# A change to a kernel

A Trainium2 kernel in raw Bass. Each change is traced through the code before it is run; then its result is given, and at the end why.

## The inputs

From the reference program:

~~~python
kernel_name = 'mk_early_fusion_d1_tok_img1024_r4_79979d'
~~~

The reference program's inputs, by name, type and shape:

~~~text
x: float32 [16, 3, 96, 96]
txt: float32 [16, 77, 256]
L0_tok_W: float32 [768, 256]
L0_tok_b: float32 [256]
L0_tok_cls_token: float32 [1, 1, 256]
L0_tok_pos_embedding: float32 [1, 37, 256]
L0_tok_gamma: float32 [256]
L0_tok_beta: float32 [256]
L0_attn_W_dq: float32 [128, 256]
L0_attn_W_uq: float32 [256, 128]
L0_attn_W_dkv: float32 [128, 256]
L0_attn_W_uk: float32 [256, 128]
L0_attn_W_uv: float32 [256, 128]
L0_attn_W_o: float32 [256, 256]
L0_ffn_w_gate: float32 [1024, 256]
L0_ffn_w_up: float32 [1024, 256]
L0_ffn_w_down: float32 [256, 1024]
~~~

## The kernel

This version passes the check below. Parts that the changes do not touch are left out, as marked.

~~~python
from contextlib import ExitStack
import concourse.bass as bass
from concourse import mybir
F32 = mybir.dt.float32
BF16 = mybir.dt.bfloat16
ALU = mybir.AluOpType
ACT = mybir.ActivationFunctionType
AX_X = mybir.AxisListType.X
P = 128
BATCH = 16
PAIRS = BATCH // 2
PATCH = 16
SIDE = 6
NPATCH = SIDE * SIDE
IMG = NPATCH + 1
TXT = 77
T = IMG + TXT
E = 256
EK = E // P
PK = 3 * PATCH * PATCH // P
B_AT = 64
ROWS = B_AT + IMG
HEADS = 16
HS = E // HEADS
LAT = 128
BANKS = 4
HPB = HEADS // BANKS
PARTS = 3
COPIES = 8
SHIFT = P - T
INNER = 1024
IK = INNER // P
HALF = INNER // 2
EPS = 1e-5
TINY = 1e-5
QMAX = 127.0
MAGIC = 1.5 * 2.0 ** 23
NEG = -1e30
def fusion_kernel(nc, patches, txt, tok_w, tok_b, cls, pos, gamma, beta, w_dq, w_uqT, w_dkv, w_uk,
                  w_uv, w_oT, w_gateT, w_upT, w_downT, identity, masks, out):
    with ExitStack() as ctx:
        def sb(name, shape, dt=F32):
            return ctx.enter_context(nc.sbuf_tensor(name, shape, dt))
        def psum(name, shape):
            return ctx.enter_context(nc.psum_tensor(name, shape, F32))
        def sem(name):
            return ctx.enter_context(nc.semaphore(name))
# ... lines 48 to 66 left out
        wg_f = sb("wg_f", [P, EK * INNER])
        wu_f = sb("wu_f", [P, EK * INNER])
        wd_f = sb("wd_f", [P, IK * E])
        wg = sb("wg", [P, EK, INNER], BF16)
        wu = sb("wu", [P, EK, INNER], BF16)
        wd = sb("wd", [P, IK, E], BF16)
        ones = sb("ones", [P, P])
        eps_t = sb("eps_t", [P, 2])
        w_abs = sb("w_abs", [P, 4])
        w_mean = sb("w_mean", [P, 4])
        w_inv = sb("w_inv", [P, 4])
        w_fac = sb("w_fac", [P, 4])
# ... lines 79 to 122 left out
        U_ps = psum("U_ps", [P, 512])
# ... lines 124 to 135 left out
        ld_ffn = sem("ld_ffn")
# ... lines 137 to 148 left out
        wabs = sem("wabs")
        wsum = sem("wsum")
        wscale = sem("wscale")
        wstep = sem("wstep")
        wternary = sem("wternary")
        s_emb_ps = sem("s_emb_ps")
        s_emb = sem("s_emb")
# ... lines 156 to 168 left out
        s_xnT = sem("s_xnT")
        s_qk_ps = sem("s_qk_ps")
        s_parta = sem("s_parta")
        s_rest = sem("s_rest")
# ... lines 173 to 177 left out
        s_v = sem("s_v")
# ... lines 179 to 182 left out
        s_nmT = sem("s_nmT")
# ... lines 184 to 187 left out
        s_y = sem("s_y")
# ... lines 189 to 210 left out
        N_CONST, N_TOK, N_ROW, N_ATTN, N_FFN, N_TXT = 80, 16, 96, 96, 48, 48
        ZERO_ROWS = 2
        def hrow(i, x, a=0, b=T):
            return h[a:b, bass.ds(i * 2 + x, 1), :].rearrange("p o e -> p (o e)")
        block = ctx.enter_context(nc.Block())
        @block.sync
        def _(sp):
            sp.dma_start(pat[:], patches[0]).then_inc(ld_pat, 16)
            sp.dma_start(w_emb[:], tok_w.rearrange("(k p) e -> p k e", p=P)).then_inc(ld_tok, 16)
            sp.dma_start(ident[:], identity).then_inc(ld_const, 16)
            sp.dma_start(dq_sb[:], w_dq).then_inc(ld_attn, 16)
            sp.dma_start(uqT_sb[:], w_uqT).then_inc(ld_attn, 16)
            sp.dma_start(dkv_sb[:], w_dkv).then_inc(ld_attn, 16)
            sp.dma_start(uk_sb[:], w_uk.rearrange("(k p) e -> p k e", p=P)).then_inc(ld_attn, 16)
            sp.dma_start(uv_sb[:], w_uv.rearrange("(k p) e -> p k e", p=P)).then_inc(ld_attn, 16)
            sp.dma_start(oT_sb[:], w_oT.rearrange("(k p) e -> p k e", p=P)).then_inc(ld_attn, 16)
            sp.dma_start(wg_f[:].rearrange("p (k e) -> p k e", k=EK),
                         w_gateT.rearrange("(k p) e -> p k e", p=P)).then_inc(ld_ffn, 16)
            sp.dma_start(wu_f[:].rearrange("p (k e) -> p k e", k=EK),
                         w_upT.rearrange("(k p) e -> p k e", p=P)).then_inc(ld_ffn, 16)
            sp.dma_start(wd_f[:].rearrange("p (k e) -> p k e", k=IK),
                         w_downT.rearrange("(k p) e -> p k e", p=P)).then_inc(ld_ffn, 16)
            def load_patches(i):
                sp.wait_ge(s_emb_ps, i)
                sp.dma_start(pat[:], patches[bass.ds(i, 1)].rearrange("o p k r -> (o p) k r"))\
                    .then_inc(ld_pat, 16)
            def store(i):
                sp.wait_ge(s_res, i * 2 + 1)
                sp.dma_start(out[bass.ds(i * 2, 1)].rearrange("o t e -> (o t) e"), res[0:T, 0])\
                    .then_inc(stored, 16)
                sp.wait_ge(s_res, i * 2 + 2)
                o = out[bass.ds(i * 2 + 1, 1)].rearrange("o t e -> (o t) e")
                sp.dma_start(o[IMG:IMG + B_AT], res[0:B_AT, 1]).then_inc(stored, 16)
                sp.dma_start(o[0:IMG], res[B_AT:ROWS, 1]).then_inc(stored, 16)
                sp.dma_start(o[ROWS:T], res[ROWS:T, 1]).then_inc(stored, 16)
            load_patches(1)
            load_patches(2)
            with sp.Fori(1, PAIRS - 2) as i:
                load_patches(i + 2)
                store(i - 1)
            for i in range(PAIRS - 2, PAIRS + 1):
                store(i - 1)
            sp.wait_ge(stored, PAIRS * 64)
        @block.gpsimd
        def _(pool):
            pool.memset(tokbias[:], 0.0).then_inc(zero_rows, 1)
            pool.memset(posrow[:], 0.0).then_inc(zero_rows, 1)
            pool.memset(nhalf[:], -0.5).then_inc(set_pool, 1)
            pool.memset(ones[:], 1.0).then_inc(set_pool, 1)
            pool.memset(stT[:], 0.0).then_inc(set_pool, 1)
            pool.memset(vone[:], 1.0).then_inc(set_pool, 1)
            pool.memset(eps_t[:], EPS).then_inc(set_pool, 1)
            pool.wait_ge(set_pool, 5)
            def embed(i):
                pool.wait_ge(s_emv, i + 1)
                pool.tensor_tensor(e_ve[0:ROWS], e_mv[0:ROWS, 1:2], eps_t[0:ROWS, 0:1], ALU.add).then_inc(s_eve, 1)
                pool.wait_ge(s_eve, i + 1)
                pool.tensor_tensor(e_rs[0:ROWS], e_ve[0:ROWS], nhalf[0:ROWS, 0:1], ALU.pow).then_inc(s_ers, 1)
            def ln1(i):
                pool.wait_ge(s_amv, i * 2 + 2)
                pool.tensor_tensor(a_ve[0:T], a_mv[0:T, :, 1], eps_t[0:T], ALU.add).then_inc(s_ave, 1)
                pool.wait_ge(s_ave, i + 1)
                pool.tensor_tensor(a_rs[0:T], a_ve[0:T], nhalf[0:T], ALU.pow).then_inc(s_ars, 1)
            def part_c(i, x):
                n = i * 2 + x
                pool.wait_ge(s_partb, n * 2 + 2)
                r = rest[0:T, x].rearrange("p (s h o d) -> p s h o d", s=2, h=HEADS, o=1)
                pool.tensor_tensor(stk[0:T, x, 0, :, 6:8], r[:, 0].broadcast_to([T, HEADS, 2, HS]),
                                   stk[0:T, x, 0, :, 3:4].broadcast_to([T, HEADS, 2, HS]),
                                   ALU.subtract).then_inc(s_partc, 1)
                pool.tensor_tensor(stk[0:T, x, 1, :, 2:6:3], r[:, 1].broadcast_to([T, HEADS, 2, HS]),
                                   stk[0:T, x, 1, :, 1:2].broadcast_to([T, HEADS, 2, HS]),
                                   ALU.subtract).then_inc(s_partc, 1)
            def ln2(i, x):
                pool.wait_ge(s_fmv, i * 2 + x + 1)
                pool.tensor_tensor(f_ve[0:T], f_mv[0:T, 1:2], eps_t[0:T, 0:1], ALU.add).then_inc(s_fve, 1)
                pool.wait_ge(s_fve, i * 2 + x + 1)
                pool.tensor_tensor(f_rs[0:T], f_ve[0:T], nhalf[0:T, 0:1], ALU.pow).then_inc(s_frs, 1)
            def iteration(i):
                ln2(i - 1, 0)
                part_c(i, 0)
                part_c(i, 1)
                ln2(i - 1, 1)
                embed(i + 1)
                ln1(i + 1)
            embed(0)
            ln1(0)
            part_c(0, 0)
            part_c(0, 1)
            embed(1)
            ln1(1)
            with pool.Fori(1, PAIRS - 1) as i:
                iteration(i)
            ln2(PAIRS - 2, 0)
            part_c(PAIRS - 1, 0)
            part_c(PAIRS - 1, 1)
            ln2(PAIRS - 2, 1)
            ln2(PAIRS - 1, 0)
            ln2(PAIRS - 1, 1)
        @block.scalar
        def _(act):
            act.dma_start(ident_h[:], masks[:, 0:P]).then_inc(ld_const, 16)
            act.dma_start(picks[:], masks[:, P:P * (BANKS + 2)].rearrange("p (m t) -> p m t", t=P)).then_inc(ld_const, 16)
            m = masks[:, P * (BANKS + 2):].rearrange("p (x m t) -> p x m t", x=2, t=T)
            act.dma_start(mask_sb[:], m[:, :, 0]).then_inc(ld_const, 16)
            act.dma_start(maxmask[:], m[:, :, 1:]).then_inc(ld_const, 16)
            act.wait_ge(zero_rows, ZERO_ROWS)
# ... lines 318 to 330 left out
            act.activation(w_qkv[:, :, 0:E], G_ps[:].rearrange("p (k e) -> p k e", k=EK), ACT.Copy,
                           scale=HS ** -0.5).then_inc(wq_sb, 1)
            act.copy(wqT[:].rearrange("p k e -> p (k e)"), U_ps[:]).then_inc(wq_sb, 1)
            act.wait_ge(keff_ps, 1)
            act.copy(kv_eff[:], G_ps[:]).then_inc(keff_sb, 1)
            act.wait_ge(wkv_ps, 1)
            act.copy(w_qkv[:, 0, E:3 * E], U_ps[:]).then_inc(wkv_sb, 1)
            act.wait_ge(wkv_ps, 2)
            act.copy(w_qkv[:, 1, E:3 * E], G_ps[:]).then_inc(wkv_sb, 1)
            def evac_xnT(i):
                act.wait_ge(s_xnT_ps, i + 1)
                act.copy(xnT[:].rearrange("p k t -> p (k t)"), M0[:, 0:EK * 2 * T]).then_inc(s_xnT, 1)
            def part_a(i, x):
                act.wait_ge(s_qk_ps, i * 2 + x + 1)
                q = M1[0:T].rearrange("p (s h o d) -> p s h o d", s=2, h=HEADS, o=1)
                act.copy(stk[0:T, x, 0, :, 0:3], q[:, 0].broadcast_to([T, HEADS, 3, HS])).then_inc(s_parta, 1)
                act.copy(stk[0:T, x, 1, :, 0:7:3], q[:, 1].broadcast_to([T, HEADS, 3, HS])).then_inc(s_parta, 1)
            def part_b(i, x):
                act.wait_ge(s_rest, i * 2 + x + 1)
                r = rest[0:T, x].rearrange("p (s h o d) -> p s h o d", s=2, h=HEADS, o=1)
                act.copy(stk[0:T, x, 0, :, 3:6], r[:, 0].broadcast_to([T, HEADS, 3, HS])).then_inc(s_partb, 1)
                act.copy(stk[0:T, x, 1, :, 1:8:3], r[:, 1].broadcast_to([T, HEADS, 3, HS])).then_inc(s_partb, 1)
            def evac_stack(i, x):
                for n in range(4):
                    act.wait_ge(s_stk_ps, (i * 2 + x) * 4 + n + 1)
                    act.copy(stT[:, n % 2, n // 2, 0:8 * T], St_ps[:, n, 0:8 * T]).then_inc(s_stk, 1)
            def evac_max(i, x):
                act.wait_ge(s_nmT_ps, i * 2 + x + 1)
                act.copy(maxmask[0:BANKS * PARTS, x].rearrange("p c t -> p (c t)"),
                         M1_h[0:BANKS * PARTS, 0:HPB * T]).then_inc(s_nmT, 1)
            def evac_v(i):
                act.wait_ge(s_v_ps, i + 1)
                act.copy(vone[0:T, :, :, 0:HS],
                         M0[0:T].rearrange("p (x h d) -> p x h d", x=2, h=HEADS)).then_inc(s_v, 1)
            def exp(i, x):
                for n in range(2):
                    act.wait_ge(s_st_ps, (i * 2 + x) * 2 + n + 1)
                    if not (i is 0 and x == 0):
                        act.wait_ge(s_y_ps, i * 2 + x)
                    act.activation(prob[0:T, 2 * n:2 * n + 2].rearrange("p g c t -> p g (c t)"),
                                   S_ps[0:T, 2 * n:2 * n + 2, 0:4 * T], ACT.Exp).then_inc(s_prob, 1)
            def tanh(i, x, n):
                act.wait_ge(s_gu_ps, (i * 2 + x) * 2 + n + 1)
                act.activation(th[0:T, n], G_ps[0:T], ACT.Tanh, scale=xs[0:T, 2:3]).then_inc(s_th, 1)
            def evac_hT(i, x):
                act.wait_ge(s_hT_ps, i * 2 + x + 1)
                act.copy(hT[:].rearrange("p k t -> p (k t)"), fT_ps[:, 0:IK * T]).then_inc(s_hT, 1)
            def quant(i, x):
                act.wait_ge(s_hs, (i * 2 + x) * 5 + 4)
                act.activation(hq[0:T], hid[0:T], ACT.Copy, scale=hs[0:T, 4:5], bias=MAGIC).then_inc(s_hq, 1)
            evac_xnT(0)
            part_a(0, 0)
            evac_v(0)
            part_b(0, 0)
            part_a(0, 1)
            part_b(0, 1)
            evac_stack(0, 0)
            evac_max(0, 0)
            exp(0, 0)
            evac_stack(0, 1)
            evac_max(0, 1)
            exp(0, 1)
            def ffn(i, x):
                tanh(i, x, 0)
                tanh(i, x, 1)
                quant(i, x)
                evac_hT(i, x)
            def iteration(i):
                evac_xnT(i)
                part_a(i, 0)
                evac_v(i)
                part_b(i, 0)
                part_a(i, 1)
                tanh(i - 1, 0, 0)
                part_b(i, 1)
                tanh(i - 1, 0, 1)
                evac_stack(i, 0)
                quant(i - 1, 0)
                evac_max(i, 0)
                exp(i, 0)
                evac_hT(i - 1, 0)
                evac_stack(i, 1)
                tanh(i - 1, 1, 0)
                evac_max(i, 1)
                tanh(i - 1, 1, 1)
                exp(i, 1)
                quant(i - 1, 1)
                evac_hT(i - 1, 1)
            with act.Fori(1, PAIRS) as i:
                iteration(i)
            ffn(PAIRS - 1, 0)
            ffn(PAIRS - 1, 1)
        @block.vector
        def _(dve):
            dve.wait_ge(ld_row, N_ROW)
            dve.tensor_tensor(tokbias[0:ROWS], tokbias[0:ROWS], posrow[0:ROWS], ALU.add).then_inc(set_dve, 1)
            def embed_stats(i):
                dve.wait_ge(s_emb_ps, i + 1)
                dve.tensor_tensor(emb[0:ROWS], emb_ps[0:ROWS], tokbias[0:ROWS], ALU.add).then_inc(s_emb, 1)
                dve.wait_ge(ld_txt, N_TXT)
                dve.wait_ge(s_emb, i + 1)
                dve.bn_stats(e_st[0:ROWS], emb[0:ROWS]).then_inc(s_est, 1)
                dve.wait_ge(ld_txt, N_TXT)
                dve.wait_ge(s_est, i + 1)
                dve.bn_aggr(e_mv[0:ROWS], e_st[0:ROWS]).then_inc(s_emv, 1)
            def embed_norm(i):
                dve.wait_ge(s_ers, i + 1)
                dve.tensor_scalar(embn[0:ROWS], emb[0:ROWS], e_mv[0:ROWS, 0:1], e_rs[0:ROWS, 0:1],
                                  ALU.subtract, ALU.mult).then_inc(s_embn, 1)
                dve.wait_ge(s_embn, i + 1)
                dve.tensor_tensor(emb[0:ROWS], embn[0:ROWS], gam[0:ROWS], ALU.mult).then_inc(s_embg, 1)
                dve.wait_ge(s_embg, i + 1)
                for x, at in ((0, 0), (1, B_AT)):
                    dve.tensor_tensor(hrow(i, x, at, at + IMG), emb[at:at + IMG], bet[at:at + IMG],
                                      ALU.add).then_inc(s_h[x], 1)
            def ln1_stats(i):
                for x in range(2):
                    dve.wait_ge(ld_txt, N_TXT)
                    dve.wait_ge(s_h[x], i + 1)
                    dve.bn_stats(a_st[0:T, x], hrow(i, x)).then_inc(s_ast[x], 1)
                for x in range(2):
                    dve.wait_ge(ld_txt, N_TXT)
                    dve.wait_ge(s_ast[x], i + 1)
                    dve.bn_aggr(a_mv[0:T, x], a_st[0:T, x]).then_inc(s_amv, 1)
            def ln1_norm(i):
                dve.wait_ge(s_ars, i + 1)
                if i is not 0:
                    dve.wait_ge(s_xnT_ps, i)
                for x in range(2):
                    dve.tensor_scalar(xn[0:T, x], hrow(i, x), a_mv[0:T, x, 0:1], a_rs[0:T, x:x + 1],
                                      ALU.subtract, ALU.mult).then_inc(s_xn, 1)
            def take_rest(i, x):
                n = i * 2 + x
                dve.wait_ge(s_parta, n * 2 + 2)
                dve.tensor_tensor(rest[0:T, x].rearrange("p (s h d) -> p s h d", s=2, h=HEADS),
                                  M1[0:T].rearrange("p (s h d) -> p s h d", s=2, h=HEADS),
                                  stk[0:T, x, :, :, 0], ALU.subtract).then_inc(s_rest, 1)
            def row_max(i, x):
                for j in range(BANKS):
                    dve.wait_ge(s_s_ps, (i * 2 + x) * 4 + j + 1)
                    dve.tensor_reduce(nmax[0:T, j * HPB:(j + 1) * HPB],
                                      S_ps[0:T, j, 0:HPB * T].rearrange("p (c k) -> p c k", c=HPB),
                                      AX_X, ALU.max, negate=True).then_inc(s_nmax, 1)
            def split_max(i, x):
                n = i * 2 + x
                dve.wait_ge(s_nmax, n * 4 + 4)
                whole = nmax[0:T].rearrange("p (j c) -> p j c", j=BANKS)
                left = nmax_r[0:T].rearrange("p (j c) -> p j c", j=BANKS)
                a, b, c = (nmax_p[0:T, :, :, k].rearrange("p c j -> p j c") for k in range(PARTS))
                dve.tensor_copy(a, whole).then_inc(s_nmp, 1)
                dve.wait_ge(s_nmp, n * 4 + 1)
                dve.tensor_tensor(left, whole, a, ALU.subtract).then_inc(s_nmp, 1)
                dve.wait_ge(s_nmp, n * 4 + 2)
                dve.tensor_copy(b, left).then_inc(s_nmp, 1)
                dve.wait_ge(s_nmp, n * 4 + 3)
                dve.tensor_tensor(c, left, b, ALU.subtract).then_inc(s_nmp, 1)
            def attn_out(i, x):
                dve.wait_ge(s_y_ps, i * 2 + x + 1)
                dve.reciprocal(rsum[0:T], Y_ps[0:T, :, HS]).then_inc(s_rsum, 1)
                dve.wait_ge(s_rsum, i * 2 + x + 1)
                dve.tensor_tensor(y[0:T].rearrange("p (h d) -> p h d", h=HEADS), Y_ps[0:T, :, 0:HS],
                                  rsum[0:T].rearrange("p (h o) -> p h o", o=1).broadcast_to([T, HEADS, HS]),
                                  ALU.mult).then_inc(s_y, 1)
                dve.wait_ge(s_y, i * 2 + x + 1)
                dve.tensor_tensor(hrow(i, x), hrow(i, x), y[0:T], ALU.add).then_inc(s_h2, 1)
            def ln2_stats(i, x):
                n = i * 2 + x
                dve.wait_ge(ld_txt, N_TXT)
                dve.wait_ge(s_h2, n + 1)
                dve.bn_stats(f_st[0:T], hrow(i, x)).then_inc(s_fst, 1)
                dve.wait_ge(ld_txt, N_TXT)
                dve.wait_ge(s_fst, n + 1)
                dve.bn_aggr(f_mv[0:T], f_st[0:T]).then_inc(s_fmv, 1)
            def ffn_in(i, x):
                n = i * 2 + x
                dve.wait_ge(s_frs, n + 1)
                dve.tensor_scalar(fx[0:T], hrow(i, x), f_mv[0:T, 0:1], f_rs[0:T, 0:1],
                                  ALU.subtract, ALU.mult).then_inc(s_fx, 1)
                dve.wait_ge(s_fx, n + 1)
                dve.tensor_reduce(xs[0:T, 0:1], fx[0:T], AX_X, ALU.max, apply_absolute_value=True).then_inc(s_xs, 1)
                dve.wait_ge(s_xs, n * 6 + 1)
                dve.tensor_scalar(xs[0:T, 1:2], xs[0:T, 0:1], TINY, None, ALU.max).then_inc(s_xs, 1)
                dve.wait_ge(s_xs, n * 6 + 2)
                dve.reciprocal(xs[0:T, 4:5], xs[0:T, 1:2]).then_inc(s_xs, 1)
                dve.tensor_scalar(xs[0:T, 2:3], xs[0:T, 1:2], w_fac[0:T, 0:1], None, ALU.mult).then_inc(s_xs, 1)
                dve.tensor_scalar(xs[0:T, 3:4], xs[0:T, 1:2], xs[0:T, 1:2], w_fac[0:T, 1:2],
                                  ALU.mult, ALU.mult).then_inc(s_xs, 1)
                dve.wait_ge(s_xs, n * 6 + 3)
                dve.tensor_scalar(xs[0:T, 5:6], xs[0:T, 4:5], QMAX, None, ALU.mult).then_inc(s_xs, 1)
                dve.wait_ge(s_xs, n * 6 + 6)
                dve.tensor_scalar(fq[0:T], fx[0:T], xs[0:T, 5:6], MAGIC, ALU.mult, ALU.add).then_inc(s_fq, 1)
                dve.wait_ge(s_fq, n + 1)
                dve.tensor_scalar(fqb[0:T], fq[0:T], MAGIC, None, ALU.subtract).then_inc(s_fqb, 1)
            def evac_fxT(i, x):
                dve.wait_ge(s_fxT_ps, i * 2 + x + 1)
                dve.tensor_copy(fxT[:].rearrange("p k t -> p (k t)"), fT_ps[:, 0:EK * T]).then_inc(s_fxT, 1)
            def gate_up(i, x, n):
                c = (i * 2 + x) * 2 + n
                dve.wait_ge(s_th, c + 1)
                dve.scalar_tensor_tensor(ga[0:T, n], th[0:T, n], 1.0, G_ps[0:T], ALU.add, ALU.mult).then_inc(s_ga, 1)
                dve.wait_ge(s_ga, c + 1)
                dve.tensor_tensor(hid[0:T, n * HALF:(n + 1) * HALF], ga[0:T, n], U_ps[0:T],
                                  ALU.mult).then_inc(s_hid, 1)
            def hidden_scale(i, x):
                n = i * 2 + x
                dve.wait_ge(s_hid, n * 2 + 2)
                dve.tensor_reduce(hs[0:T, 0:1], hid[0:T], AX_X, ALU.max, apply_absolute_value=True).then_inc(s_hs, 1)
                dve.wait_ge(s_hs, n * 5 + 1)
                dve.tensor_scalar(hs[0:T, 1:2], hs[0:T, 0:1], xs[0:T, 3:4], TINY, ALU.mult, ALU.max).then_inc(s_hs, 1)
                dve.wait_ge(s_hs, n * 5 + 2)
                dve.reciprocal(hs[0:T, 2:3], hs[0:T, 1:2]).then_inc(s_hs, 1)
                dve.wait_ge(s_hs, n * 5 + 3)
                dve.tensor_scalar(hs[0:T, 4:5], hs[0:T, 2:3], xs[0:T, 3:4], QMAX, ALU.mult, ALU.mult).then_inc(s_hs, 1)
                dve.tensor_scalar(hs[0:T, 5:6], hs[0:T, 1:2], w_fac[0:T, 2:3], None, ALU.mult).then_inc(s_hs, 1)
            def hidden_int(i, x):
                n = i * 2 + x
                dve.wait_ge(s_hq, n + 1)
                dve.tensor_scalar(hqb[0:T], hq[0:T], MAGIC, None, ALU.subtract).then_inc(s_hqb, 1)
            def ffn_out(i, x):
                n = i * 2 + x
                dve.wait_ge(s_d_ps, n + 1)
                dve.wait_ge(s_hs, n * 5 + 5)
                if i is not 0:
                    dve.wait_ge(stored, i * 64)
                dve.scalar_tensor_tensor(res[0:T, x], D_ps[0:T], hs[0:T, 5:6], hrow(i, x),
                                         ALU.mult, ALU.add).then_inc(s_res, 1)
            dve.wait_ge(set_dve, 1)
            dve.wait_ge(ld_tok, 3 * 16)
            embed_stats(0)
            embed_norm(0)
            dve.wait_ge(ld_txt, N_TXT)
            ln1_stats(0)
            ln1_norm(0)
            take_rest(0, 0)
            take_rest(0, 1)
            dve.wait_ge(ld_ffn, N_FFN)
            for n, w in enumerate((wg_f, wu_f, wd_f)):
                dve.tensor_reduce(w_abs[:, n:n + 1], w[:], AX_X, ALU.add, apply_absolute_value=True).then_inc(wabs, 1)
            dve.wait_ge(wsum, 1)
            dve.tensor_scalar(w_mean[:, 0:3], U_ps[:, 0:3], 1.0 / (E * INNER), TINY, ALU.mult, ALU.max).then_inc(wscale, 1)
            dve.wait_ge(wscale, 1)
            dve.reciprocal(w_inv[:, 0:3], w_mean[:, 0:3]).then_inc(wscale, 1)
            dve.tensor_scalar(w_fac[:, 0:1], w_mean[:, 0:1], 0.5 / QMAX, None, ALU.mult).then_inc(wscale, 1)
            dve.tensor_scalar(w_fac[:, 1:2], w_mean[:, 0:1], w_mean[:, 1:2], 0.5 / QMAX / QMAX,
                              ALU.mult, ALU.mult).then_inc(wscale, 1)
            dve.tensor_scalar(w_fac[:, 2:3], w_mean[:, 2:3], 1.0 / QMAX, None, ALU.mult).then_inc(wscale, 1)
            def ternary(n, w, wt):
                flat = wt[:].rearrange("p k e -> p (k e)")
                dve.wait_ge(wscale, 5)
                dve.tensor_scalar(w[:], w[:], w_inv[:, n:n + 1], MAGIC, ALU.mult, ALU.add).then_inc(wstep, 1)
                dve.wait_ge(wstep, 2 * n + 1)
                dve.tensor_scalar(flat, w[:], MAGIC, 1.0, ALU.subtract, ALU.min).then_inc(wstep, 1)
                dve.wait_ge(wstep, 2 * n + 2)
                dve.tensor_scalar(flat, flat, -1.0, None, ALU.max).then_inc(wternary, 1)
            ternary(0, wg_f, wg)
            row_max(0, 0)
            split_max(0, 0)
            embed_stats(1)
            ternary(1, wu_f, wu)
            embed_norm(1)
            row_max(0, 1)
            attn_out(0, 0)
            split_max(0, 1)
            ternary(2, wd_f, wd)
            attn_out(0, 1)
            ln2_stats(0, 0)
            ln1_stats(1)
            ln1_norm(1)
            def iteration(i, last=False):
                ffn_in(i - 1, 0)
                take_rest(i, 0)
                evac_fxT(i - 1, 0)
                take_rest(i, 1)
                ln2_stats(i - 1, 1)
                gate_up(i - 1, 0, 0)
                gate_up(i - 1, 0, 1)
                row_max(i, 0)
                split_max(i, 0)
                hidden_scale(i - 1, 0)
                ffn_in(i - 1, 1)
                hidden_int(i - 1, 0)
                if not last:
                    embed_stats(i + 1)
                evac_fxT(i - 1, 1)
                ffn_out(i - 1, 0)
                if not last:
                    embed_norm(i + 1)
                row_max(i, 1)
                split_max(i, 1)
                gate_up(i - 1, 1, 0)
                attn_out(i, 0)
                gate_up(i - 1, 1, 1)
                hidden_scale(i - 1, 1)
                ln2_stats(i, 0)
                if not last:
                    ln1_stats(i + 1)
                hidden_int(i - 1, 1)
                if not last:
                    ln1_norm(i + 1)
                attn_out(i, 1)
                ffn_out(i - 1, 1)
            with dve.Fori(1, PAIRS - 1) as i:
                iteration(i)
            iteration(PAIRS - 1, last=True)
            def ffn(i, x):
                ffn_in(i, x)
                evac_fxT(i, x)
                gate_up(i, x, 0)
                gate_up(i, x, 1)
                hidden_scale(i, x)
                hidden_int(i, x)
                ffn_out(i, x)
            ffn(PAIRS - 1, 0)
            ln2_stats(PAIRS - 1, 1)
            ffn(PAIRS - 1, 1)
        @block.tensor
        def _(pe):
            def transpose_xn(i):
                pe.wait_ge(s_xn, i * 2 + 2)
                if i is not 0:
                    pe.wait_ge(s_y, i * 2)
                for x in range(2):
                    for k in range(EK):
                        mm = pe.transpose(M0[:, (k * 2 + x) * T:(k * 2 + x + 1) * T],
                                          xn[0:T, x, k * P:(k + 1) * P], ident[0:T, 0:T])
                mm.then_inc(s_xnT_ps, 1)
            def project_qk(i, x):
                if x == 0:
                    pe.wait_ge(s_xnT, i + 1)
                    if i is not 0:
                        pe.wait_ge(s_nmT, i * 2)
                else:
                    pe.wait_ge(s_rest, i * 2 + 1)
                for k in range(EK):
                    mm = pe.matmul(M1[0:T], xnT[:, k, x * T:(x + 1) * T], w_qkv[:, k, 0:2 * E],
                                   start=k == 0, stop=k == EK - 1)
                mm.then_inc(s_qk_ps, 1)
            def project_v(i):
                for x in range(2):
                    for k in range(EK):
                        mm = pe.matmul(M0[0:T, x * E:(x + 1) * E], xnT[:, k, x * T:(x + 1) * T],
                                       w_qkv[:, k, 2 * E:3 * E], start=k == 0, stop=k == EK - 1)
                mm.then_inc(s_v_ps, 1)
            def stack(i, x):
                n = i * 2 + x
                pe.wait_ge(s_partc, n * 2 + 2)
                for m in range(4):
                    if m % 2 == 0 and not (i is 0 and x == 0):
                        pe.wait_ge(s_prob, n * 2 - 1 + m // 2)
                    for hd in range(8):
                        mm = pe.transpose(St_ps[:, m, hd * T:(hd + 1) * T],
                                          stk[0:T, x, m % 2, m // 2 * 8 + hd].rearrange("p g d -> p (g d)"),
                                          ident_h[0:T, 0:T])
                    mm.then_inc(s_stk_ps, 1)
            def scores(i, x):
                for j in range(BANKS):
                    if j % 2 == 0:
                        pe.wait_ge(s_stk, (i * 2 + x) * 4 + j + 2)
                    pe.matmul(S_ps[:, j, 0:HPB * T], picks[:, BANKS],
                              mask_sb[:, x:x + 1].broadcast_to([P, HPB, T]), start=True, stop=False)
                    for c in range(HPB):
                        at = (j % 2 * HPB + c) * T
                        mm = pe.matmul(S_ps[:, j, c * T:(c + 1) * T], stT[:, 0, j // 2, at:at + P], stT[:, 1, j // 2, at:at + T],
                                       start=False, stop=c == HPB - 1)
                    mm.then_inc(s_s_ps, 1)
            def scores_T(i, x):
                for j in range(BANKS):
                    pe.wait_ge(s_nmax, (i * 2 + x) * 4 + j + 1)
                    for c in range(HPB):
                        at = (j % 2 * HPB + c) * T
                        pe.matmul(S_ps[:, j, c * T:(c + 1) * T], stT[:, 1, j // 2, at:at + P], stT[:, 0, j // 2, at:at + T],
                                  start=c == 0, stop=False)
            def transpose_max(i, x):
                pe.wait_ge(s_nmp, (i * 2 + x) * 4 + 4)
                for c in range(HPB):
                    mm = pe.transpose(M1_h[0:BANKS * PARTS, c * T:(c + 1) * T],
                                      nmax_p[0:T, c].rearrange("p j k -> p (j k)"), ident_h[0:T, 0:T])
                mm.then_inc(s_nmT_ps, 1)
            def add_max_mask(i, x):
                pe.wait_ge(s_nmT, i * 2 + x + 1)
                for j in range(BANKS):
                    mm = pe.matmul(S_ps[:, j, 0:HPB * T], picks[:, j],
                                   maxmask[:, x].rearrange("p c t -> p (c t)"), start=False, stop=True)
                    if j % 2:
                        mm.then_inc(s_st_ps, 1)
            def values(i, x):
                pe.wait_ge(s_prob, (i * 2 + x) * 2 + 2)
                pe.wait_ge(s_v, i + 1)
                if x == 1:
                    pe.wait_ge(s_y, i * 2 + 1)
                for hd in range(HEADS):
                    mm = pe.matmul(Y_ps[0:T, hd], prob[0:T, hd // HPB, hd % HPB], vone[0:T, x, hd],
                                   start=True, stop=True)
                mm.then_inc(s_y_ps, 1)
            def embed(i):
                pe.wait_ge(ld_pat, (i + 1) * 16)
                for k in range(PK):
                    mm = pe.matmul(emb_ps[0:ROWS], pat[:, k], w_emb[:, k], start=k == 0, stop=k == PK - 1)
                mm.then_inc(s_emb_ps, 1)
            def transpose_fx(i, x):
                n = i * 2 + x
                pe.wait_ge(s_fqb, n + 1)
                if not (i is 0 and x == 0):
                    pe.wait_ge(s_hT, n)
                for k in range(EK):
                    mm = pe.transpose(fT_ps[:, k * T:(k + 1) * T], fqb[0:T, k * P:(k + 1) * P], ident_h[0:T, 0:T])
                mm.then_inc(s_fxT_ps, 1)
            def gate_up(i, x, n):
                c = (i * 2 + x) * 2 + n
                if n == 0:
                    pe.wait_ge(s_fxT, i * 2 + x + 1)
                    if not (i is 0 and x == 0):
                        pe.wait_ge(s_res, i * 2 + x)
                else:
                    pe.wait_ge(s_hid, c)
                for ps, w in ((G_ps, wg), (U_ps, wu)):
                    for k in range(EK):
                        mm = pe.matmul(ps[0:T], fxT[:, k], w[:, k, n * HALF:(n + 1) * HALF],
                                       start=k == 0, stop=k == EK - 1)
                mm.then_inc(s_gu_ps, 1)
            def transpose_hid(i, x):
                pe.wait_ge(s_hqb, i * 2 + x + 1)
                for k in range(IK):
                    mm = pe.transpose(fT_ps[:, k * T:(k + 1) * T], hqb[0:T, k * P:(k + 1) * P], ident_h[0:T, 0:T])
                mm.then_inc(s_hT_ps, 1)
            def down(i, x):
                pe.wait_ge(s_hT, i * 2 + x + 1)
                for k in range(IK):
                    mm = pe.matmul(D_ps[0:T], hT[:, k], wd[:, k], start=k == 0, stop=k == IK - 1)
                mm.then_inc(s_d_ps, 1)
# ... lines 761 to 774 left out
            mm.then_inc(keff_ps, 1)
            pe.wait_ge(keff_sb, 1)
            for k, ps in enumerate((U_ps, G_ps)):
                pe.matmul(ps[:], dkv_sb[:, k * P:(k + 1) * P], kv_eff[:], start=True, stop=True).then_inc(wkv_ps, 1)
            pe.wait_ge(set_pool, 5)
            transpose_xn(0)
            pe.wait_ge(s_emb, 1)
            pe.wait_ge(wkv_sb, 2)
            project_qk(0, 0)
            project_v(0)
            project_qk(0, 1)
            stack(0, 0)
            pe.wait_ge(wabs, 3)
            pe.matmul(U_ps[:, 0:3], ones[:], w_abs[:, 0:3], start=True, stop=True).then_inc(wsum, 1)
            scores(0, 0)
            scores_T(0, 0)
            pe.wait_ge(s_rest, 2)
            transpose_max(0, 0)
            add_max_mask(0, 0)
            embed(1)
            stack(0, 1)
            values(0, 0)
            scores(0, 1)
            scores_T(0, 1)
            pe.wait_ge(s_emb, 2)
            transpose_max(0, 1)
            add_max_mask(0, 1)
            values(0, 1)
            pe.wait_ge(wternary, 3)
            def iteration(i, last=False):
                transpose_xn(i)
                transpose_fx(i - 1, 0)
                project_qk(i, 0)
                project_v(i)
                gate_up(i - 1, 0, 0)
                project_qk(i, 1)
                gate_up(i - 1, 0, 1)
                stack(i, 0)
                scores(i, 0)
                scores_T(i, 0)
                pe.wait_ge(s_rest, i * 2 + 2)
                transpose_max(i, 0)
                add_max_mask(i, 0)
                transpose_hid(i - 1, 0)
                down(i - 1, 0)
                if not last:
                    pe.wait_ge(s_nmT, i * 2 + 1)
                    embed(i + 1)
                transpose_fx(i - 1, 1)
                stack(i, 1)
                gate_up(i - 1, 1, 0)
                scores(i, 1)
                values(i, 0)
                scores_T(i, 1)
                if not last:
                    pe.wait_ge(s_emb, i + 2)
                transpose_max(i, 1)
                gate_up(i - 1, 1, 1)
                add_max_mask(i, 1)
                transpose_hid(i - 1, 1)
                down(i - 1, 1)
                values(i, 1)
            with pe.Fori(1, PAIRS - 1) as i:
                iteration(i)
            iteration(PAIRS - 1, last=True)
            for x in range(2):
                transpose_fx(PAIRS - 1, x)
                gate_up(PAIRS - 1, x, 0)
                gate_up(PAIRS - 1, x, 1)
                transpose_hid(PAIRS - 1, x)
                down(PAIRS - 1, x)
def kernel(x, txt, L0_tok_W, L0_tok_b, L0_tok_cls_token, L0_tok_pos_embedding, L0_tok_gamma, L0_tok_beta,
           L0_attn_W_dq, L0_attn_W_uq, L0_attn_W_dkv, L0_attn_W_uk, L0_attn_W_uv, L0_attn_W_o,
           L0_ffn_w_gate, L0_ffn_w_up, L0_ffn_w_down):
    import ml_dtypes
    import numpy as np
# ... lines 851 to 865 left out
    for n, o in enumerate((order, order_b)):
# ... lines 867 to 869 left out
        masks[SHIFT:P, at + T:at + (1 + HPB) * T] = np.tile(m.T, (1, HPB))
# ... lines 871 to 879 left out
    args = {k: nc.dram_tensor(k, v.shape, mybir.dt.from_np(v.dtype), kind="ExternalInput").ap()
            for k, v in arrays.items()}
    out = nc.dram_tensor("out", (BATCH, T, E), F32, kind="ExternalOutput").ap()
# ... lines 883 to 886 left out
~~~

## The check

Each version is built for the chip and then run in the instruction-level simulator with its race detector on. The run must end, and the outputs must be finite and agree with the reference within bounds. A version can fail by a data race, a semaphore race, a deadlock, NaN or inf, wrong values, a read of memory that it has not written, or a refusal by the build. The simulator fills memory that was never written with NaN and refuses most reads of bytes that still belong to an earlier tile.

## Change 1, to the kernel above

~~~diff
--- before.py
+++ after.py
@@ -286,26 +286,21 @@
                 pool.tensor_tensor(f_ve[0:T], f_mv[0:T, 1:2], eps_t[0:T, 0:1], ALU.add).then_inc(s_fve, 1)
                 pool.wait_ge(s_fve, i * 2 + x + 1)
                 pool.tensor_tensor(f_rs[0:T], f_ve[0:T], nhalf[0:T, 0:1], ALU.pow).then_inc(s_frs, 1)
-            def iteration(i):
-                ln2(i - 1, 0)
+            def iteration(i, last=False):
                 part_c(i, 0)
                 part_c(i, 1)
-                ln2(i - 1, 1)
-                embed(i + 1)
-                ln1(i + 1)
+                if i is not 0:
+                    ln2(i - 1, 1)
+                if not last:
+                    embed(i + 1)
+                    ln1(i + 1)
+                ln2(i, 0)
             embed(0)
             ln1(0)
-            part_c(0, 0)
-            part_c(0, 1)
-            embed(1)
-            ln1(1)
+            iteration(0)
             with pool.Fori(1, PAIRS - 1) as i:
                 iteration(i)
-            ln2(PAIRS - 2, 0)
-            part_c(PAIRS - 1, 0)
-            part_c(PAIRS - 1, 1)
-            ln2(PAIRS - 2, 1)
-            ln2(PAIRS - 1, 0)
+            iteration(PAIRS - 1, last=True)
             ln2(PAIRS - 1, 1)
         @block.scalar
         def _(act):
@@ -378,48 +373,46 @@
             def quant(i, x):
                 act.wait_ge(s_hs, (i * 2 + x) * 5 + 4)
                 act.activation(hq[0:T], hid[0:T], ACT.Copy, scale=hs[0:T, 4:5], bias=MAGIC).then_inc(s_hq, 1)
+            def iteration(i, last=False):
+                ffn = i is not 0
+                part_b(i, 0)
+                part_a(i, 1)
+                if ffn:
+                    tanh(i - 1, 0, 0)
+                evac_v(i)
+                part_b(i, 1)
+                evac_stack(i, 0)
+                if ffn:
+                    tanh(i - 1, 0, 1)
+                    quant(i - 1, 0)
+                evac_max(i, 0)
+                exp(i, 0)
+                if ffn:
+                    evac_hT(i - 1, 0)
+                evac_stack(i, 1)
+                if not last:
+                    evac_xnT(i + 1)
+                if ffn:
+                    tanh(i - 1, 1, 0)
+                    tanh(i - 1, 1, 1)
+                evac_max(i, 1)
+                exp(i, 1)
+                if ffn:
+                    quant(i - 1, 1)
+                    evac_hT(i - 1, 1)
+                if not last:
+                    part_a(i + 1, 0)
             evac_xnT(0)
             part_a(0, 0)
-            evac_v(0)
-            part_b(0, 0)
-            part_a(0, 1)
-            part_b(0, 1)
-            evac_stack(0, 0)
-            evac_max(0, 0)
-            exp(0, 0)
-            evac_stack(0, 1)
-            evac_max(0, 1)
-            exp(0, 1)
-            def ffn(i, x):
-                tanh(i, x, 0)
-                tanh(i, x, 1)
-                quant(i, x)
-                evac_hT(i, x)
-            def iteration(i):
-                evac_xnT(i)
-                part_a(i, 0)
-                evac_v(i)
-                part_b(i, 0)
-                part_a(i, 1)
-                tanh(i - 1, 0, 0)
-                part_b(i, 1)
-                tanh(i - 1, 0, 1)
-                evac_stack(i, 0)
-                quant(i - 1, 0)
-                evac_max(i, 0)
-                exp(i, 0)
-                evac_hT(i - 1, 0)
-                evac_stack(i, 1)
-                tanh(i - 1, 1, 0)
-                evac_max(i, 1)
-                tanh(i - 1, 1, 1)
-                exp(i, 1)
-                quant(i - 1, 1)
-                evac_hT(i - 1, 1)
-            with act.Fori(1, PAIRS) as i:
+            iteration(0)
+            with act.Fori(1, PAIRS - 1) as i:
                 iteration(i)
-            ffn(PAIRS - 1, 0)
-            ffn(PAIRS - 1, 1)
+            iteration(PAIRS - 1, last=True)
+            for x in range(2):
+                tanh(PAIRS - 1, x, 0)
+                tanh(PAIRS - 1, x, 1)
+                quant(PAIRS - 1, x)
+                evac_hT(PAIRS - 1, x)
         @block.vector
         def _(dve):
             dve.wait_ge(ld_row, N_ROW)
@@ -562,18 +555,18 @@
             ln1_stats(0)
             ln1_norm(0)
             take_rest(0, 0)
-            take_rest(0, 1)
-            dve.wait_ge(ld_ffn, N_FFN)
-            for n, w in enumerate((wg_f, wu_f, wd_f)):
-                dve.tensor_reduce(w_abs[:, n:n + 1], w[:], AX_X, ALU.add, apply_absolute_value=True).then_inc(wabs, 1)
-            dve.wait_ge(wsum, 1)
-            dve.tensor_scalar(w_mean[:, 0:3], U_ps[:, 0:3], 1.0 / (E * INNER), TINY, ALU.mult, ALU.max).then_inc(wscale, 1)
-            dve.wait_ge(wscale, 1)
-            dve.reciprocal(w_inv[:, 0:3], w_mean[:, 0:3]).then_inc(wscale, 1)
-            dve.tensor_scalar(w_fac[:, 0:1], w_mean[:, 0:1], 0.5 / QMAX, None, ALU.mult).then_inc(wscale, 1)
-            dve.tensor_scalar(w_fac[:, 1:2], w_mean[:, 0:1], w_mean[:, 1:2], 0.5 / QMAX / QMAX,
-                              ALU.mult, ALU.mult).then_inc(wscale, 1)
-            dve.tensor_scalar(w_fac[:, 2:3], w_mean[:, 2:3], 1.0 / QMAX, None, ALU.mult).then_inc(wscale, 1)
+            def weight_scales():
+                dve.wait_ge(ld_ffn, N_FFN)
+                for n, w in enumerate((wg_f, wu_f, wd_f)):
+                    dve.tensor_reduce(w_abs[:, n:n + 1], w[:], AX_X, ALU.add, apply_absolute_value=True).then_inc(wabs, 1)
+                dve.wait_ge(wsum, 1)
+                dve.tensor_scalar(w_mean[:, 0:3], U_ps[:, 0:3], 1.0 / (E * INNER), TINY, ALU.mult, ALU.max).then_inc(wscale, 1)
+                dve.wait_ge(wscale, 1)
+                dve.reciprocal(w_inv[:, 0:3], w_mean[:, 0:3]).then_inc(wscale, 1)
+                dve.tensor_scalar(w_fac[:, 0:1], w_mean[:, 0:1], 0.5 / QMAX, None, ALU.mult).then_inc(wscale, 1)
+                dve.tensor_scalar(w_fac[:, 1:2], w_mean[:, 0:1], w_mean[:, 1:2], 0.5 / QMAX / QMAX,
+                                  ALU.mult, ALU.mult).then_inc(wscale, 1)
+                dve.tensor_scalar(w_fac[:, 2:3], w_mean[:, 2:3], 1.0 / QMAX, None, ALU.mult).then_inc(wscale, 1)
             def ternary(n, w, wt):
                 flat = wt[:].rearrange("p k e -> p (k e)")
                 dve.wait_ge(wscale, 5)
@@ -582,73 +575,83 @@
                 dve.tensor_scalar(flat, w[:], MAGIC, 1.0, ALU.subtract, ALU.min).then_inc(wstep, 1)
                 dve.wait_ge(wstep, 2 * n + 2)
                 dve.tensor_scalar(flat, flat, -1.0, None, ALU.max).then_inc(wternary, 1)
-            ternary(0, wg_f, wg)
-            row_max(0, 0)
-            split_max(0, 0)
-            embed_stats(1)
-            ternary(1, wu_f, wu)
-            embed_norm(1)
-            row_max(0, 1)
-            attn_out(0, 0)
-            split_max(0, 1)
-            ternary(2, wd_f, wd)
-            attn_out(0, 1)
-            ln2_stats(0, 0)
-            ln1_stats(1)
-            ln1_norm(1)
             def iteration(i, last=False):
-                ffn_in(i - 1, 0)
-                take_rest(i, 0)
-                evac_fxT(i - 1, 0)
+                ffn = i is not 0
+                if ffn:
+                    evac_fxT(i - 1, 0)
                 take_rest(i, 1)
-                ln2_stats(i - 1, 1)
-                gate_up(i - 1, 0, 0)
-                gate_up(i - 1, 0, 1)
+                if ffn:
+                    attn_out(i - 1, 1)
+                    ln2_stats(i - 1, 1)
+                    gate_up(i - 1, 0, 0)
+                    gate_up(i - 1, 0, 1)
+                else:
+                    weight_scales()
+                if not last:
+                    embed_stats(i + 1)
+                if ffn:
+                    hidden_scale(i - 1, 0)
                 row_max(i, 0)
                 split_max(i, 0)
-                hidden_scale(i - 1, 0)
-                ffn_in(i - 1, 1)
-                hidden_int(i - 1, 0)
-                if not last:
-                    embed_stats(i + 1)
-                evac_fxT(i - 1, 1)
-                ffn_out(i - 1, 0)
+                if ffn:
+                    hidden_int(i - 1, 0)
+                    ffn_in(i - 1, 1)
+                else:
+                    ternary(0, wg_f, wg)
                 if not last:
                     embed_norm(i + 1)
+                    ln1_stats(i + 1)
+                if ffn:
+                    evac_fxT(i - 1, 1)
+                    ffn_out(i - 1, 0)
+                else:
+                    ternary(1, wu_f, wu)
+                if not last:
+                    ln1_norm(i + 1)
+                if ffn:
+                    gate_up(i - 1, 1, 0)
                 row_max(i, 1)
                 split_max(i, 1)
-                gate_up(i - 1, 1, 0)
+                if ffn:
+                    gate_up(i - 1, 1, 1)
                 attn_out(i, 0)
-                gate_up(i - 1, 1, 1)
-                hidden_scale(i - 1, 1)
+                if ffn:
+                    hidden_scale(i - 1, 1)
                 ln2_stats(i, 0)
-                if not last:
-                    ln1_stats(i + 1)
-                hidden_int(i - 1, 1)
-                if not last:
-                    ln1_norm(i + 1)
-                attn_out(i, 1)
-                ffn_out(i - 1, 1)
+                if ffn:
+                    hidden_int(i - 1, 1)
+                else:
+                    ternary(2, wd_f, wd)
+                ffn_in(i, 0)
+                if ffn:
+                    ffn_out(i - 1, 1)
+                if not last:
+                    take_rest(i + 1, 0)
+            iteration(0)
             with dve.Fori(1, PAIRS - 1) as i:
                 iteration(i)
             iteration(PAIRS - 1, last=True)
-            def ffn(i, x):
-                ffn_in(i, x)
-                evac_fxT(i, x)
-                gate_up(i, x, 0)
-                gate_up(i, x, 1)
-                hidden_scale(i, x)
-                hidden_int(i, x)
-                ffn_out(i, x)
-            ffn(PAIRS - 1, 0)
+            evac_fxT(PAIRS - 1, 0)
+            attn_out(PAIRS - 1, 1)
             ln2_stats(PAIRS - 1, 1)
-            ffn(PAIRS - 1, 1)
+            gate_up(PAIRS - 1, 0, 0)
+            gate_up(PAIRS - 1, 0, 1)
+            hidden_scale(PAIRS - 1, 0)
+            hidden_int(PAIRS - 1, 0)
+            ffn_in(PAIRS - 1, 1)
+            evac_fxT(PAIRS - 1, 1)
+            ffn_out(PAIRS - 1, 0)
+            gate_up(PAIRS - 1, 1, 0)
+            gate_up(PAIRS - 1, 1, 1)
+            hidden_scale(PAIRS - 1, 1)
+            hidden_int(PAIRS - 1, 1)
+            ffn_out(PAIRS - 1, 1)
         @block.tensor
         def _(pe):
             def transpose_xn(i):
                 pe.wait_ge(s_xn, i * 2 + 2)
                 if i is not 0:
-                    pe.wait_ge(s_y, i * 2)
+                    pe.wait_ge(s_v, i)
                 for x in range(2):
                     for k in range(EK):
                         mm = pe.transpose(M0[:, (k * 2 + x) * T:(k * 2 + x + 1) * T],
@@ -666,6 +669,8 @@
                                    start=k == 0, stop=k == EK - 1)
                 mm.then_inc(s_qk_ps, 1)
             def project_v(i):
+                if i is not 0:
+                    pe.wait_ge(s_y, i * 2)
                 for x in range(2):
                     for k in range(EK):
                         mm = pe.matmul(M0[0:T, x * E:(x + 1) * E], xnT[:, k, x * T:(x + 1) * T],
@@ -713,9 +718,11 @@
                                    maxmask[:, x].rearrange("p c t -> p (c t)"), start=False, stop=True)
                     if j % 2:
                         mm.then_inc(s_st_ps, 1)
-            def values(i, x):
+            def values(i, x, last=False):
                 pe.wait_ge(s_prob, (i * 2 + x) * 2 + 2)
                 pe.wait_ge(s_v, i + 1)
+                if not last:
+                    pe.wait_ge(s_xnT, i + 2)
                 if x == 1:
                     pe.wait_ge(s_y, i * 2 + 1)
                 for hd in range(HEADS):
@@ -781,64 +788,60 @@
             pe.wait_ge(s_emb, 1)
             pe.wait_ge(wkv_sb, 2)
             project_qk(0, 0)
-            project_v(0)
-            project_qk(0, 1)
-            stack(0, 0)
-            pe.wait_ge(wabs, 3)
-            pe.matmul(U_ps[:, 0:3], ones[:], w_abs[:, 0:3], start=True, stop=True).then_inc(wsum, 1)
-            scores(0, 0)
-            scores_T(0, 0)
-            pe.wait_ge(s_rest, 2)
-            transpose_max(0, 0)
-            add_max_mask(0, 0)
-            embed(1)
-            stack(0, 1)
-            values(0, 0)
-            scores(0, 1)
-            scores_T(0, 1)
-            pe.wait_ge(s_emb, 2)
-            transpose_max(0, 1)
-            add_max_mask(0, 1)
-            values(0, 1)
-            pe.wait_ge(wternary, 3)
             def iteration(i, last=False):
-                transpose_xn(i)
-                transpose_fx(i - 1, 0)
-                project_qk(i, 0)
+                ffn = i is not 0
+                project_qk(i, 1)
+                if ffn:
+                    gate_up(i - 1, 0, 0)
                 project_v(i)
-                gate_up(i - 1, 0, 0)
-                project_qk(i, 1)
-                gate_up(i - 1, 0, 1)
                 stack(i, 0)
+                if ffn:
+                    gate_up(i - 1, 0, 1)
+                else:
+                    pe.wait_ge(wabs, 3)
+                    pe.matmul(U_ps[:, 0:3], ones[:], w_abs[:, 0:3], start=True, stop=True).then_inc(wsum, 1)
+                if not last:
+                    pe.wait_ge(s_rest, i * 2 + 2)
+                    embed(i + 1)
                 scores(i, 0)
                 scores_T(i, 0)
-                pe.wait_ge(s_rest, i * 2 + 2)
+                if last:
+                    pe.wait_ge(s_rest, i * 2 + 2)
+                else:
+                    pe.wait_ge(s_emb, i + 2)
                 transpose_max(i, 0)
                 add_max_mask(i, 0)
-                transpose_hid(i - 1, 0)
-                down(i - 1, 0)
-                if not last:
-                    pe.wait_ge(s_nmT, i * 2 + 1)
-                    embed(i + 1)
-                transpose_fx(i - 1, 1)
+                if ffn:
+                    transpose_hid(i - 1, 0)
+                    down(i - 1, 0)
+                    transpose_fx(i - 1, 1)
                 stack(i, 1)
-                gate_up(i - 1, 1, 0)
+                if ffn:
+                    gate_up(i - 1, 1, 0)
+                if not last:
+                    transpose_xn(i + 1)
                 scores(i, 1)
-                values(i, 0)
+                if ffn:
+                    gate_up(i - 1, 1, 1)
+                values(i, 0, last)
                 scores_T(i, 1)
-                if not last:
-                    pe.wait_ge(s_emb, i + 2)
                 transpose_max(i, 1)
-                gate_up(i - 1, 1, 1)
                 add_max_mask(i, 1)
-                transpose_hid(i - 1, 1)
-                down(i - 1, 1)
-                values(i, 1)
+                if ffn:
+                    transpose_hid(i - 1, 1)
+                    down(i - 1, 1)
+                if not last:
+                    project_qk(i + 1, 0)
+                transpose_fx(i, 0)
+                values(i, 1, last)
+            iteration(0)
+            pe.wait_ge(wternary, 3)
             with pe.Fori(1, PAIRS - 1) as i:
                 iteration(i)
             iteration(PAIRS - 1, last=True)
             for x in range(2):
-                transpose_fx(PAIRS - 1, x)
+                if x == 1:
+                    transpose_fx(PAIRS - 1, 1)
                 gate_up(PAIRS - 1, x, 0)
                 gate_up(PAIRS - 1, x, 1)
                 transpose_hid(PAIRS - 1, x)
~~~

### Trace

1. Inventory by hunk.
- Pool: `ln2(i, 0)` moves to the end of its own iteration, `ln2(i - 1, 1)` follows part_c. Touches f_ve, f_rs, s_fmv, s_frs.
- ACT: `evac_xnT(i + 1)` and `part_a(i + 1, 0)` are pulled into iteration i, `evac_v` moves behind part_a(i,1), iteration 0 and the last are peeled.
- DVE: `weight_scales()` becomes a function. `attn_out(i,1)` and `evac_fxT(i,0)` slip to the next iteration; `ffn_in(i,0)` and `take_rest(i+1,0)` come forward. Touches rest, xs, fqb, y, h, f_mv.
- PE: transpose_xn waits `s_v, i` instead of `s_y, i*2`; project_v gains `s_y, i * 2`; values gains `s_xnT, i + 2`. embed(i+1) moves before scores(i,0) behind `s_rest`; project_qk(i+1,0) and transpose_fx(i,0) move to the end of iteration i. Touches M0, M1, fT_ps, emb_ps.

2. M0. The waits imply that Y_ps shares M0 (the declarations are left out). Order on PE in trip i: project_v(i), transpose_xn(i+1), values(i,0), values(i,1).
- project_v(i) overwrites Y(i-1,1): `s_y` 2i needs the 2i-th s_y increment, attn_out(i-1,1). Its Y_ps reads end there.
- transpose_xn(i+1) waits `s_v` i+1, so evac_v(i) has read M0.
- values(i,0) waits `s_xnT` i+2, so evac_xnT(i+1) has read M0. values(i,1) waits `s_y` 2i+1.
- Trip 0: s_v 1, s_xnT 2, s_y 1. Last trip: no transpose, and `if not last` drops the s_xnT wait that would never be met (s_xnT ends at PAIRS).
Every M0 writer is covered.

3. xnT in SBUF: can evac_xnT(i+1) overwrite it under project_v(i) or project_qk(i,1)? It waits s_xnT_ps i+2, incremented by a transpose issued after both; the Trainium skill states that matmuls complete in program order. vone: evac_v(i) waits s_v_ps i+1, from project_v(i), later on PE than values(i-1,1). xn: ln1_norm(i+1) waits s_xnT_ps i+1, so transpose_xn(i) has read it.

4. M1, which the waits imply also holds emb_ps and M1_h. Trip i:
- project_qk(i,1) waits s_rest 2i+1; take_rest itself waits s_parta 2n+2, so the ACT reads are over as well.
- embed(i+1) waits s_rest 2i+2, after both readers of qk(i,1).
- transpose_max(i,0) follows `s_emb` i+2; embed_stats(i+1) has read the bank. In the last trip it follows s_rest instead.
- transpose_max(i,1) follows add_max_mask(i,0), which waited s_nmT 2i+1.
- project_qk(i+1,0) waits s_nmT 2i+2.
For i=0: s_rest 2, s_emb 2, s_nmT 1, then 2. No gap.

5. stk and rest. Does part_a(i+1,0), at the end of ACT trip i, overwrite stk[.,0] in use? ACT has passed evac_stack(i,0), whose s_stk_ps follows stack(i,0), which follows s_partc for (i,0). take_rest(i+1,0) overwrites rest[.,0] after s_parta of that part_a, so part_b(i,0) and part_c(i,0) are finished.

6. FFN scratch.
- xs: ffn_in(i,0) follows gate_up(i-1,1,1), which waited s_th, and hidden_scale(i-1,1). The later ffn_out(i-1,1) reads hs, not xs.
- fqb: ffn_in(i-1,1) follows evac_fxT(i-1,0), which proves transpose_fx(i-1,0) done; ffn_in(i,0) follows evac_fxT(i-1,1).
- fxT: evac_fxT(i,0) follows all gate_up(i-1,1,*).
- hs: ffn_out(i-1,0) precedes hidden_scale(i-1,1). hqb: hidden_int(i-1,1) follows ffn_out(i-1,0), which waited s_d_ps, later than transpose_hid.
- f_mv and f_rs: ln2_stats(i-1,1) follows ffn_in(i-1,0); ln2_stats(i,0) follows ffn_in(i-1,1). The s_fmv order stays (0,0),(0,1),(1,0), matching `i * 2 + x + 1` on Pool.

7. fT_ps. transpose_fx(i,0) waits s_hT 2i, so evac_hT(i-1,1) has read it. Is D_ps(i-1,1), still unread by ffn_out(i-1,1), overwritten? The earlier order put transpose_fx(i-1,1) before ffn_out(i-1,0) too, so their bytes used are disjoint. A shared bank would let this PE write meet the DVE read of D_ps, since ffn_out now follows ffn_in(i,0) with no wait between. Whether they share is in left-out declarations; the printed lines show no such overlap. In trip 0, the use of U_ps for wsum ends before s_fqb, since w_mean is read earlier on DVE, and ACT reads were covered by `wkv_sb` 2.

8. Deadlock, trip 0.
- PE: qk(0,1) needs take_rest(0,0), placed before iteration(0) on DVE. DVE take_rest(0,1) needs part_a(0,1), after part_b(0,0) on ACT.
- weight_scales waits wsum; PE gives it after stack(0,0) (s_partc from Pool, after ACT part_b) and wabs 3.
- embed(1), scores(0,0), row_max, split_max, then ternary(0), embed_norm(1) (Pool embed(1) follows part_c), ln1_norm(1).
- transpose_xn(1), evac_xnT(1) after evac_stack(0,1), values(0,0), attn_out(0,0), Pool ln2(0,0) after ln1(1), ffn_in(0,0).
- project_qk(1,0) precedes transpose_fx(0,0) on PE, and part_a(1,0) then frees take_rest(1,0). values(0,1) needs s_prob 4. wternary 3 precedes ffn_in on DVE. This completes.

9. Deadlock, middle trip.
- PE gate_up(i-1,0,0) needs s_fxT (first on DVE) and s_res 2(i-1), from ffn_out(i-2,1) at the end of the previous DVE trip. ACT tanh precedes evac_v(i); project_v(i) needs attn_out(i-1,1), which needs values(i-1,1), last of PE trip i-1.
- DVE embed_stats(i+1) needs embed(i+1), after gate_up(i-1,0,1) and s_rest. hidden_scale then frees quant, which precedes evac_max(i,0) on ACT.
- hidden_int frees transpose_hid; evac_hT(i-1,0) frees transpose_fx(i-1,1); evac_fxT and ffn_out(i-1,0) free gate_up(i-1,1,0).
- ln1_norm precedes DVE gate_up(i-1,1,0), matching transpose_xn after PE gate_up. tanh(i-1,1,1) waits PE gate_up after scores(i,1); its s_hid comes before row_max(i,1).
- exp(i,1) needs values(i,0), earlier than add_max_mask(i,1). quant(i-1,1), hidden_int, transpose_hid follow, then evac_hT.
No circle.

10. SP and tail. load(i+1) is issued after store(i-3), whose ffn_out(i-3,1) lies in DVE trip i-2, before embed(i+1) needs it. ffn_out(i-1,0) waits stored (i-1)*64, reached by store(i-2). Tail: PE transposes x=0 inside the last trip and only x=1 afterwards; DVE has evac_fxT(P-1,0), attn_out(P-1,1), ln2_stats(P-1,1), and Pool ends with ln2(P-1,1). Counts match on all four engines.

11. Builder matters. `i + 1` for i=0 gives 1, so `i is not 0` adds the wait as wanted; iteration(0) takes the plain integer. No new operand form or buffer appears.

12. Weighing: no fault was found in the printed lines. The riskiest new access is transpose_xn(i+1) in M0 between V and Y, closed by `pe.wait_ge(s_v, i)` and by `pe.wait_ge(s_xnT, i + 2)`. The remaining doubt is the unseen bank sharing of fT_ps and D_ps. The forecast is a pass.

Verdict before the run: it passes the check (chance of passing: 86 in 100).

### Result

The version passed the check.

## Why change 1 passed

A near version deadlocked:

~~~text
DeadlockException: Deadlock detected!
simulate(): machine quiescent with 45 timeline(s) still parked — deadlock:
  core 0 I-180: parked on SemWait { wait: SyncWait { sync_type: semaphore, id: 143, ant_name: Some("s_partb"), wait_mode: sem_ge_reg, wait_value: None, wait_reg: Some("Pool_tmp_177") }, receive_overhead_ns: 35 }
  core 0 I-1841: parked on SemWait { wait: SyncWait { sync_type: semaphore, id: 176, ant_name: Some("s_hqb"), wait_mode: sem_ge_reg, wait_value: None, wait_reg: Some("PE_tmp_1690") }, receive_overhead_ns: 29 }
~~~

From that version to this one:

~~~diff
--- before.py
+++ after.py
@@ -811,8 +811,7 @@
                     pe.wait_ge(s_emb, i + 2)
                 transpose_max(i, 0)
+                add_max_mask(i, 0)
                 if ffn:
                     transpose_hid(i - 1, 0)
-                add_max_mask(i, 0)
-                if ffn:
                     down(i - 1, 0)
                     transpose_fx(i - 1, 1)
@@ -828,8 +827,7 @@
                 scores_T(i, 1)
                 transpose_max(i, 1)
+                add_max_mask(i, 1)
                 if ffn:
                     transpose_hid(i - 1, 1)
-                add_max_mask(i, 1)
-                if ffn:
                     down(i - 1, 1)
                 if not last:
~~~

The easiest break is the in-order loop between PE and ACT. On ACT, `quant(i - 1, 1)` stands behind `exp(i, 1)`, which waits on `s_st_ps`, raised only by PE's `add_max_mask(i, 1)`. PE's `transpose_hid(i - 1, 1)` waits on `s_hqb`. That comes from `hidden_int(i - 1, 1)`, which waits on `s_hq`, raised by that same `quant`. This version is safe because `add_max_mask(i, 1)` is issued before `transpose_hid(i - 1, 1)`.

The near version had them the other way round in hunk 2: PE waited on `s_hqb`, so the mask matmuls were never issued, `exp` never ran, and neither `quant` nor `hidden_int` followed. I-1841, parked on `s_hqb` through `PE_tmp_1690`, is that PE wait. The message does not print its value, but I-180 points to x=1: Pool reaches the next trip's `part_c` only past `ln1(i + 1)`, which needs `ln1_stats(i + 1)`, and that stands behind `hidden_int(i - 1, 0)` on DVE. I-180, Pool on `s_partb`, is downstream: `part_c(i + 1, 0)` needs an ACT `part_b` that is never reached.

Hunk 1's swap closes no such loop: `quant(i - 1, 0)` stands before `evac_max(i, 0)`, and `hidden_int(i - 1, 0)` needs only `split_max(i, 0)` before it.

The kernel before the change was protected by the same order of those two calls. The rule comes from the code: a blocked wait holds back everything later in that engine's stream.

The trace in hindsight. The forecast was right. Step 9 decided it: it places `add_max_mask(i,1)` before "quant(i-1,1), hidden_int, transpose_hid", exactly the order that the near version broke, though it did not flag this as the tightest place. Recounted against the code, one item of step 1 is false: `evac_fxT(i,0)` does not slip to the next iteration, since both versions call `evac_fxT(i - 1, 0)` inside `iteration(i)`. Nothing later in the trace rests on it. Steps 2 and 4 infer from the waits which tensors share M0 and M1, and step 7 infers that the bytes used in fT_ps and D_ps are disjoint and leaves a shared bank open; the declarations are left out. The pass shows only that the check reported no fault with `ffn_out(i-1,1)` behind `ffn_in(i,0)`; it does not show which tensors share a bank. A chip was not run.

To carry over. When software-pipelined stages are reordered across in-order engines, check each PE wait on an earlier stage's result: the chain that produces it, here through ACT's `quant` behind `exp`, must not need a matmul that PE issues only after that wait.
